# Cross-attention followed by a product-key expert feed-forward layer

A Trainium2 kernel in raw Bass, and a series of changes to it. Each change is traced through the code, then its result is given.

The first phase runs `SLOTS` attention slots, and in its later slots the vector engine also chooses experts for the first `NA` of 16 token tiles; all engines then meet at `phase`. The second phase walks slots -1 to 8 of 16 steps each, with slots 2 to 5 traced once in a two-pass `Fori`. There the vector engine builds one-hots in `oh` and `oj`, gpsimd multiplies `oj` by token weights into `ow`, and the tensor engine forms coefficients, hidden values and outputs, while the remaining tiles are chosen in between. SP stores each chosen tile to `tok_d` and loads it back into one of four `tokT` buffers. Semaphores order everything: counters such as `oh_rdy`, `ow_rdy` and `c_mm` between engines, and `Steps`, with a count kept in Python, inside one engine.

## The inputs

The reference program's inputs, by name, type and shape:

~~~text
x: float32 [4, 512, 256]
ctx_1024: float32 [4, 512, 256]
L0_xattn_Wq: float32 [256, 256]
L0_xattn_bq: float32 [256]
L0_xattn_Wk: float32 [256, 256]
L0_xattn_bk: float32 [256]
L0_xattn_Wv: float32 [256, 256]
L0_xattn_bv: float32 [256]
L0_xattn_Wo: float32 [256, 256]
L0_xattn_bo: float32 [256]
L0_ffn_norm_w: float32 [256]
L0_ffn_wq: float32 [256, 2048]
L0_ffn_keys: float32 [8, 64, 2, 128]
L0_ffn_expert_down: float32 [4096, 256]
L0_ffn_expert_up: float32 [4096, 256]
~~~

## The kernel

This version passes the check below. Parts that the changes do not touch are left out, as marked.

~~~python
import numpy as np
import concourse.bass as bass
from concourse import mybir
from contextlib import ExitStack
F32 = mybir.dt.float32
BF16 = mybir.dt.bfloat16
I32 = mybir.dt.int32
U32 = mybir.dt.uint32
ALU = mybir.AluOpType
ACT = mybir.ActivationFunctionType
AX = mybir.AxisListType
B, S, D = 4, 512, 256
NT = B * S
P = 128
KD = D // P
H, DK = 16, 16
HG = 4
NG = B * H // HG
TB = S // P
NSLOT = 6
QPART = (0, 0, 1, 1, 0, 2)
KPART = (0, 1, 0, 1, 2, 0)
SK = NSLOT * DK
MR = 2
EPS = 1e-5
FH, NK, TOPK = 8, 64, 16
NE = NK * NK
HP = FH * 2
JL = NE // P
TILES = NT // P
CH = 2
TC = CH * P
TK = 16
BPT = P // TK
ROWS = [TOPK // (a + 1) for a in range(TOPK)]
NC = sum(ROWS)
SEGS = []
# ... lines 38 to 42 left out
GONE = float(np.float32(-3.0e38))
PBITS, LOW = 25, 6
class Arena:
    def __init__(self, tensor, words):
        self.tensor, self.words, self.at = tensor, words, 0
    def take(self, words, dt=F32):
        a = self.at
        self.at += (words + 7) // 8 * 8
        assert self.at <= self.words, self.at
        v = self.tensor[:, a:a + words]
        return v if dt == F32 else v.bitcast(dt)
def build(nc, x, ctx_in, Wq, bq, Wk, bk, Wv, bv, Wo, bo, norm_w, wq, keys, down, up, out):
    ctx = ExitStack()
    with ctx:
        def sem(name):
            return ctx.enter_context(nc.semaphore(name))
        parts_d = nc.dram_tensor("parts_d", (B, 2, 3, D, S), BF16, kind="Internal").ap()
        mrow_d = nc.dram_tensor("mrow_d", (NG, MR * HG, S), BF16, kind="Internal").ap()
        x1_d = nc.dram_tensor("x1_d", (NT, D), F32, kind="Internal").ap()
        xn_d = nc.dram_tensor("xn_d", (P, KD, NT + P), F32, kind="Internal").ap()
        downT_d = nc.dram_tensor("downT_d", (P, KD, JL, P), F32, kind="Internal").ap()
        tok_d = nc.dram_tensor("tok_d", (TILES * P, 5 * P), BF16, kind="Internal").ap()
        WORDS = 53200
        mem = Arena(ctx.enter_context(nc.sbuf_tensor("mem", [P, WORDS], F32)), WORDS)
        psum = [ctx.enter_context(nc.psum_tensor(f"bank{i}", [P, 512], F32)) for i in range(8)]
# ... lines 68 to 131 left out
        kyT = mem.take(2 * NK).rearrange("p (c n) -> p c n", c=2)
        mem.at = mark
        downT = mem.take(KD * JL * P).rearrange("p (k j e) -> p k j e", k=KD, j=JL)
        up_sb = mem.take(JL * D).rearrange("p (j d) -> p j d", j=JL)
        iota = mem.take(P * TK // 2, BF16).rearrange("p (c t) -> p c t", c=P)
        coef = [mem.take(JL * TC).rearrange("p (j t) -> p j t", j=JL) for _ in range(2)]
        xm = [mem.take(KD * TC).rearrange("p (k t) -> p k t", k=KD) for _ in range(2)]
        oh = [mem.take(P * TK // 2, BF16).rearrange("p (c t) -> p c t", c=P) for _ in range(2)]
        oj = [mem.take(JL * TK // 2, BF16).rearrange("p (c t) -> p c t", c=JL) for _ in range(2)]
        ow = [mem.take(3 * JL * TK // 2, BF16).rearrange("p (w c t) -> p w c t", w=3, c=JL) for _ in range(2)]
        gm = [mem.take(2 * TC).rearrange("p (j t) -> p j t", j=2) for _ in range(4)]
        tokT = [mem.take(5 * P // 2, BF16).rearrange("p (c t) -> p c t", c=5) for _ in range(4)]
        outT = mem.take(KD * TC).rearrange("p (k t) -> p k t", k=KD)
        xr = mem.take(CH * D).rearrange("p (t d) -> p t d", t=CH)
        SLOTS = NG + 5
        NA = 6
        TASKS = ([("search", h) for h in range(FH)] + [("candidates", 0)] + [("choose", s) for s in range(4)] +
                 [("keys", 0)] + [("extract", s) for s in range(4)])
        def spread(n_tiles, first, steps):
            n = n_tiles * len(TASKS)
            return [(first + t * (steps - first) // n, t // len(TASKS), *TASKS[t % len(TASKS)]) for t in range(n)]
        def choice_start(tile):
            return 2 * HG + 2 * tile
        choice = {}
        for _t in range(NA):
            for _s, _, _kind, _i in spread(1, 5, 32):
                choice.setdefault((choice_start(_t) + _s // 16, _s % 16), []).append((_t, _kind, _i))
        before = [(0, "xT", (0, 0)), (0, "xT", (0, 1)), (0, "cT", (0, 0)), (0, "cT", (0, 1)), (0, "proj", (0, 0)),
                  (0, "proj", (0, 1)), (0, "proj", (0, 2)), (0, "proj", (0, 3)), (0, "v", (0, 0)), (0, "v", (0, 1))]
        plan = []
        for g in range(SLOTS):
# ... lines 163 to 178 left out
            if g % 2 == 0 and g >= choice_start(0):
                tile = (g - choice_start(0)) // 2
                if tile < NA:
                    ev += [(1, "sim", (tile, 0)), (2, "sim", (tile, 1))]
                if 1 <= tile <= NA:
                    ev.append((6, "tok", tile - 1))
            if g < JL // 2:
                ev.append((7, "down", g))
            if g < HP // 2:
# ... lines 188 to 192 left out
        def place(name, index):
            e = order[(name, index)]
            return e % 2, e // 2, psum[6 + e % 2]
        def wait_taken(eng, name, index):
            bank, n, _ = place(name, index)
            eng.wait_ge(misc_read[bank], n + 1)
        def wait_filled(eng, name, index):
            bank, n, ps = place(name, index)
            eng.wait_ge(misc_full[bank], n + 1)
            return ps, misc_read[bank]
        consts = sem("consts")
        w_ld = sem("w_ld")
        x_ld = [sem(f"x_ld{i}") for i in range(3)]
        c_ld = [sem(f"c_ld{i}") for i in range(2)]
        ln_stat = sem("ln_stat")
        ln_rstd = sem("ln_rstd")
        ln_out = sem("ln_out")
        split = sem("split")
        part_wr = [sem(f"part_wr{i}") for i in range(4)]
        st_ld = [sem(f"st_ld{i}") for i in range(4)]
        mr_wr = [sem(f"mr_wr{i}") for i in range(2)]
        mr_ld = [sem(f"mr_ld{i}") for i in range(4)]
        s_full = sem("s_full")
        s_max = sem("s_max")
        mp_done = sem("mp_done")
        t_full = sem("t_full")
        p_ready = sem("p_ready")
        pv_done = sem("pv_done")
        o_ev = sem("o_ev")
        nrm = sem("nrm")
        e_stat = sem("e_stat")
        e_scale = sem("e_scale")
        e_fin = sem("e_fin")
        e_out = sem("e_out")
# ... lines 227 to 232 left out
        HBN = 8
# ... lines 234 to 242 left out
        sim_ev = sem("sim_ev")
        dve_step = sem("dve_step")
        pool_step = sem("pool_step")
        st1 = sem("st1")
        cix = sem("cix")
        key = sem("key")
        dec_w = sem("dec_w")
        dec = sem("dec")
        wsp = sem("wsp")
        tok_mm = sem("tok_mm")
        tok_ev = sem("tok_ev")
        tok_wr = sem("tok_wr")
        tokT_ld = [sem(f"tokT_ld{i}") for i in range(4)]
        oh_rdy = sem("oh_rdy")
        ow_rdy = sem("ow_rdy")
        c_mm = sem("c_mm")
        c_ev = sem("c_ev")
        g_mm = sem("g_mm")
        g_act = sem("g_act")
        m_rdy = sem("m_rdy")
        o_mm = sem("o_mm")
        ot_ev = sem("ot_ev")
        fin_mm = sem("fin_mm")
        fin_add = sem("fin_add")
        out_wr = sem("out_wr")
        def sim_filled(eng, tile):
            if isinstance(tile, int) and tile < NA:
                if tile >= 0:
                    wait_filled(eng, "sim", (tile, 1))
            else:
                eng.wait_ge(sim_mm, tile * 2 - (2 * NA - 2))
        def sim_taken(eng, tile):
            if isinstance(tile, int) and tile < NA:
                wait_taken(eng, "sim", (tile, 0))
                wait_taken(eng, "sim", (tile, 1))
            else:
                eng.wait_ge(sim_ev, tile * 2 - (2 * NA - 2))
        def tok_filled(eng, tile):
            if isinstance(tile, int) and tile < NA:
                if tile >= 0:
                    wait_filled(eng, "tok", tile)
            else:
                eng.wait_ge(tok_mm, tile - (NA - 1))
        def at_least(eng, s, value):
            if isinstance(value, int) and value <= 0:
                return
            eng.wait_ge(s, value)
        class Steps:
            def __init__(self, eng, s):
                self.eng, self.s, self.n = eng, s, 0
            def count(self, instruction):
                instruction.then_inc(self.s, 1)
                self.n += 1
                return self.n
            def after(self, n):
                self.eng.wait_ge(self.s, n)
            def all(self):
                if self.n:
                    self.after(self.n)
            def restart(self):
                if self.n:
                    self.after(self.n)
                    self.eng.sem_clear(self.s)
                    self.n = 0
        def runs(eng, run):
            run(-1, 1, NA, 1, -1)
            run(0, 2, NA + 1, 3, 0)
            with eng.Fori(0, 2) as i:
                run(i * 2 + 2, 2, i * 3 + (NA + 4), 3, None)
            run(6, 1, TILES, 0, 6)
            run(7, 1, TILES, 0, 7)
            run(8, 1, TILES, 0, 8)
        def on(k, lo, hi):
            return k is None or lo <= k <= hi
        def walk(k0, n_slots, t0, n_tiles, kk0):
            tasks = spread(n_tiles, 0, 16 * n_slots)
            turned = t0 - 2 if kk0 in (None, 0, 6) else t0 - 1
            for x in range(16 * n_slots):
                sl = x // 16
                kk = None if kk0 is None else kk0 + sl
                par = (0 if kk0 is None else kk0) + sl
                now = {"tasks": [(t0 + t, kind, i) for s, t, kind, i in tasks if s == x],
                       "fetch": [t0 + (t + 1) for s, t, kind, i in tasks if s == x and (kind, i) == ("search", 4)],
                       "mult": [(t0 + (t + 1), x - s) for s, t, kind, i in tasks
                                if x - s in (0, 1) and (kind, i) == ("choose", 3)],
                       "turn": [t0 + t for s, t, kind, i in tasks if s + 3 == x and (kind, i) == ("extract", 3)]}
                if x == 2 and kk0 in (None, 0, 6):
                    now["turn"].insert(0, t0 - 1)
                if now["turn"]:
                    turned = now["turn"][-1]
                now["turned"] = turned
                yield x % 16, k0 + sl, par % 2, kk, now
        def back(k, par, kk, q, lag):
            q -= lag
            if q >= 0:
                return k, par, kk, q
            return k - 1, 1 - par, None if kk is None else kk - 1, q + 16
        block = ctx.enter_context(nc.Block())
        @block.sync
        def _(sp):
# ... lines 343 to 351 left out
            def load_x(b):
                if b >= 3:
                    wait_taken(sp, "o", (b - 3, 1))
                sp.dma_start(x_sb[b % 3], x[b].rearrange("(t p) d -> p t d", p=P)).then_inc(x_ld[b % 3], 16)
                if b >= 2:
                    wait_taken(sp, "cT", (b - 2, 1))
                sp.dma_start(c_sb[b % 2], ctx_in[b].rearrange("(t p) d -> p t d", p=P)).then_inc(c_ld[b % 2], 16)
            def store_parts(b, n):
                sp.wait_ge(split, 4 * (4 * b + n + 1))
                dst = parts_d[b, n % 2, :, (n // 2) * P:(n // 2 + 1) * P, :].rearrange("c p t -> p c t")
                sp.dma_start(dst, part[n % 2]).then_inc(part_wr[n], 16)
            def load_stacks(g):
                b, r = g // HG, g % HG
                for n in (2 * (r // 2), 2 * (r // 2) + 1):
                    sp.wait_ge(part_wr[n], 16 * (b + 1))
                if g >= 4:
                    sp.wait_ge(pv_done, 4 * (g - 3))
                for w, (dst, pick) in enumerate(((qst, QPART), (kst, KPART))):
                    for s, c in enumerate(pick):
                        src = parts_d[b, w, c, r * HG * DK:(r + 1) * HG * DK, :].rearrange("(h d) t -> d h t", d=DK)
                        sp.dma_start(dst[g % 4][s * DK:(s + 1) * DK], src).then_inc(st_ld[g % 4], 16)
            def relay_max(g):
                wait_taken(sp, "max", g)
                sp.dma_start(mrow_d[g], mrow[g % 2][0:MR * HG, :]).then_inc(mr_wr[g % 2], 16)
                sp.wait_ge(mr_wr[g % 2], 16 * (g // 2 + 1))
                sp.dma_start(qst[g % 4][SK:SK + MR], mrow_d[g].rearrange("(c h) t -> c h t", c=MR)).then_inc(mr_ld[g % 4], 16)
# ... lines 378 to 389 left out
            def store_half(b, e):
                n = 2 * b + e
                rows = slice(b * S + e * TC, b * S + (e + 1) * TC)
                sp.wait_ge(e_out, 2 * (n + 1))
                sp.dma_start(x1_d[rows, :].rearrange("(t p) d -> p t d", p=P), x1[e]).then_inc(x1_wr[e], 16)
                wait_taken(sp, "yT", (b, e))
                sp.dma_start(xn_d[:, :, rows], xnT[e]).then_inc(xn_wr[e], 16)
                if n == HBN - 1:
                    sp.dma_start(xn_d[:, :, NT:NT + P], xnT[e][:, :, TC - P:TC]).then_inc(xn_wr[e], 16)
            def load_sim_input(tile):
                if not isinstance(tile, int) or tile > 0:
                    sim_filled(sp, tile - 1)
                sp.dma_start(xs, xn_d[:, :, bass.ds(tile * P, P)]).then_inc(xs_ld, 16)
            def store_choice(tile):
                if isinstance(tile, int) and tile < NA:
                    wait_taken(sp, "tok", tile)
                else:
                    sp.wait_ge(tok_ev, tile - (NA - 1))
                sp.dma_start(tok_d[bass.ds(tile * P, P), :], tokS.rearrange("p c t -> p (c t)")).then_inc(tok_wr, 16)
            load_x(0)
# ... lines 410 to 415 left out
            for g in range(SLOTS):
# ... lines 417 to 427 left out
                if r == 3 and b >= 1:
                    store_half(b - 1, 0)
                    store_half(b - 1, 1)
                if g < JL // 2:
                    wait_taken(sp, "down", g)
                    sp.dma_start(downT_d[:, :, 2 * g:2 * g + 2, :], dT[g % 2]).then_inc(dT_wr[g % 2], 16)
                tile = (g + 1 - choice_start(0)) // 2
                if g == choice_start(tile) - 1 and 0 <= tile < NA:
                    for e in range(2):
                        sp.wait_ge(xn_wr[e], 16 * (tile // TB + 1))
                    load_sim_input(tile)
                if g == choice_start(tile) and 1 <= tile <= NA:
                    store_choice(tile - 1)
            for s in (*x1_wr, xn_wr[0]):
                sp.wait_ge(s, 16 * B)
            sp.wait_ge(xn_wr[1], 16 * (B + 1))
            for s in dT_wr:
                sp.wait_ge(s, 16 * (JL // 4))
            sp.wait_ge(tok_wr, 16 * NA)
            sp.sem_inc(phase, 1)
            sp.wait_ge(phase, 5)
            def load_choice(tile, r):
                if isinstance(tile, int):
                    at_least(sp, ow_rdy, (tile - 3) * BPT)
                sp.wait_ge(tok_wr, (tile + 1) * 16)
                sp.dma_start(tokT[r].rearrange("p c t -> p (c t)"), tok_d[bass.ds(tile * P, P), :]).then_inc(tokT_ld[r], 16)
            load_choice(0, 0)
            load_sim_input(NA)
            load_choice(1, 1)
            JQ = JL // 4
            for i in range(4):
                sp.dma_start(downT[:, :, i * JQ:(i + 1) * JQ, :], downT_d[:, :, i * JQ:(i + 1) * JQ, :]).then_inc(dt_ld[i], 16)
            for i in range(4):
                src = up.rearrange("(p j) d -> p j d", j=JL)[:, i * JQ:(i + 1) * JQ, :]
                sp.dma_start(up_sb[:, i * JQ:(i + 1) * JQ, :], src).then_inc(up_ld[i], 16)
            def run(*where):
                for q, k, par, kk, now in walk(*where):
                    if q == 0 and on(kk, 1, 8):
                        at_least(sp, out_wr, (k - 1) * 16)
                        sp.dma_start(xr, x1_d[bass.ds((k - 1) * TC, TC), :].rearrange("(t p) d -> p t d", p=P))\
                          .then_inc(xr_ld, 16)
                    if q == 2 and on(kk, -1, 6):
                        at_least(sp, g_mm, k * 16)
                        sp.dma_start(xm[1 - par], xn_d[:, :, bass.ds((k + 1) * TC, TC)]).then_inc(xm_ld[1 - par], 16)
                    for tile in now["turn"]:
                        store_choice(tile)
                    for tile in now["fetch"]:
                        load_sim_input(tile)
                    if q == 6 and on(kk, 1, 8):
                        sp.wait_ge(fin_add, k)
                        dst = out.rearrange("b s d -> (b s) d")[bass.ds((k - 1) * TC, TC), :]
                        sp.dma_start(dst.rearrange("(t p) d -> p t d", p=P), xr).then_inc(out_wr, 16)
                    if q == 6 and on(kk, 0, 6):
                        load_choice(k * 2 + 3, 3 if par == 0 else 1)
                    if q == 15 and on(kk, -1, 5):
                        load_choice(k * 2 + 4, 0 if par == 0 else 2)
            runs(sp, run)
            sp.wait_ge(out_wr, 8 * 16)
        @block.gpsimd
        def _(pool):
# ... lines 488 to 506 left out
            def candidate_numbers(u):
                at_least(pool, st1, (u + 1) * FH)
                at_least(pool, key, u)
                if isinstance(u, int) and u == 0:
                    pool.wait_ge(pcd, 1)
                steps.all()
                ii = i16
                n0 = steps.count(nc.gpsimd.tensor_tensor(i64, ii[:, :, 0, :], k64.unsqueeze(2).to_broadcast([P, FH, TOPK]),
                                                         ALU.mult))
                steps.after(n0)
                for a, rows, n, at in SEGS:
                    o = cidx[:, :, at:at + rows * n].rearrange("p h (a b) -> p h a b", a=rows)
                    i0 = i64[:, :, a:a + rows].unsqueeze(3).to_broadcast([P, FH, rows, n])
                    i1 = ii[:, :, 1, 0:n].unsqueeze(2).to_broadcast([P, FH, rows, n])
                    if rows == 1:
                        o, i0, i1 = o[:, :, 0, :], i0[:, :, 0, :], i1[:, :, 0, :]
                    steps.count(nc.gpsimd.tensor_tensor(o, i0, i1, ALU.add))
                steps.all()
                nc.gpsimd.tensor_tensor(cidx, cidx, pcode, ALU.add).then_inc(cix, 1)
            def weight_parts(v):
                w, c = wf, tok
                pool.wait_ge(dec_w, v + 1)
                tok_filled(pool, v - 1)
                steps.all()
                n = steps.count(nc.gpsimd.tensor_tensor(c[:, 2, :], w, one.to_broadcast([P, P]), ALU.mult))
                steps.after(n)
                n = steps.count(nc.gpsimd.tensor_tensor(wres, w, c[:, 2, :], ALU.subtract))
                steps.after(n)
                n = steps.count(nc.gpsimd.tensor_copy(c[:, 3, :], wres))
                steps.after(n)
                nc.gpsimd.tensor_tensor(c[:, 4, :], wres, c[:, 3, :], ALU.subtract).then_inc(wsp, 1)
            def first_rstd(b):
                pool.wait_ge(ln_stat, 8 * (b + 1))
                nc.gpsimd.tensor_scalar(rstd[0], mv[:, :, 1], EPS, None, ALU.add).then_inc(ln_rstd, 1)
                pool.wait_ge(ln_rstd, 2 * b + 1)
                nc.gpsimd.tensor_tensor(rstd[1], rstd[0], half, ALU.pow).then_inc(ln_rstd, 1)
            def split_projection(b, n):
# ... lines 544 to 546 left out
                if b or n >= 2:
                    pool.wait_ge(part_wr[(n + 2) % 4], 16 * (b if n < 2 else b + 1))
                nc.gpsimd.tensor_copy(c[:, 0, :], f).then_inc(split, 1)
                pool.wait_ge(split, 4 * e + 1)
# ... lines 551 to 555 left out
            def second_scale(n):
# ... lines 557 to 559 left out
                if n:
                    pool.wait_ge(e_out, 2 * n)
                nc.gpsimd.tensor_scalar(a, mve[:, :, 1], EPS, None, ALU.add).then_inc(e_scale, 1)
                pool.wait_ge(e_scale, base + 1)
                nc.gpsimd.tensor_tensor(r, a, half[:, 0:CH], ALU.pow).then_inc(e_scale, 1)
                pool.wait_ge(e_scale, base + 2)
                nc.gpsimd.tensor_tensor(v1, mve[:, :, 1], r, ALU.mult).then_inc(e_scale, 1)
                pool.wait_ge(e_scale, base + 3)
                nc.gpsimd.tensor_tensor(v2, v1, r, ALU.mult).then_inc(e_scale, 1)
                pool.wait_ge(e_scale, base + 4)
                nc.gpsimd.tensor_scalar(v3, v2, EPS, None, ALU.add).then_inc(e_scale, 1)
                pool.wait_ge(e_scale, base + 5)
                nc.gpsimd.tensor_tensor(v2, v3, half[:, 0:CH], ALU.pow).then_inc(e_scale, 1)
                pool.wait_ge(e_scale, base + 6)
                nc.gpsimd.tensor_tensor(s2, v2, r, ALU.mult).then_inc(e_fin, 1)
            first_rstd(0)
            for n in range(4):
                split_projection(0, n)
            for g in range(SLOTS):
                b, r = g // HG, g % HG
                tile = (g - choice_start(0)) // 2
                ends = g == choice_start(tile) + 1 and 0 <= tile < NA
                if r == 0 and b + 1 < B:
                    first_rstd(b + 1)
                if ends:
                    steps.restart()
                    candidate_numbers(tile)
                if r == 1 and b + 1 < B:
# ... lines 588 to 594 left out
            pool.wait_ge(e_fin, 2 * B)
            pool.sem_inc(phase, 1)
            pool.wait_ge(phase, 5)
            numbers = coef[0].rearrange("p j t -> p (j t)")[:, 0:P * TK].bitcast(I32).rearrange("p (c t) -> p c t", c=P)
            nc.gpsimd.iota(numbers, pattern=[[1, P], [0, TK]], base=0, channel_multiplier=0).then_inc(iconst, 1)
            pool.wait_ge(iconst, 1)
            nc.gpsimd.tensor_copy(iota, numbers).then_inc(iconst, 1)
            def weigh(c, par, q):
                pool.wait_ge(oh_rdy, c * 2 + 2)
                at_least(pool, c_mm, c - 1)
                i0 = oj[q % 2].unsqueeze(1).to_broadcast([P, 3, JL, TK])
                t0 = q % BPT * TK
                i1 = tokT[2 * (1 - par) + q // BPT][:, 2:5, t0:t0 + TK].unsqueeze(2).to_broadcast([P, 3, JL, TK])
                nc.gpsimd.tensor_tensor(ow[q % 2], i0, i1, ALU.mult).then_inc(ow_rdy, 1)
            def run(*where):
                steps.restart()
                for q, k, par, kk, now in walk(*where):
                    for tile, kind, i in now["tasks"]:
                        if kind == "candidates":
                            candidate_numbers(tile)
                    if on(kk, -1, 6):
                        weigh((k + 1) * 16 + q, par, q)
                    for tile, kind, i in now["tasks"]:
                        if (kind, i) == ("extract", 3):
                            weight_parts(tile)
            runs(pool, run)
        @block.scalar
        def _(act):
            act.wait_ge(w_ld, 12 * 16)
            def take(name, index):
                if name in ("o", "oT"):
                    return
                ps, done = wait_filled(act, name, index)
                if name in ("xT", "cT"):
                    b, e = index
                    dst = xT if name == "xT" else cT
                    src = ps[:, :].rearrange("p (k t) -> p k t", k=KD)
                    nc.scalar.copy(dst[:, :, e * TC:(e + 1) * TC], src).then_inc(done, 1)
                elif name == "proj":
                    b, n = index
                    if b or n >= 2:
                        act.wait_ge(split, 4 * (4 * b + n - 1))
                    nc.scalar.activation(proj[n % 2], ps[:, :], ACT.Identity, bias=bqk[:, n % 2, n // 2:n // 2 + 1])\
                      .then_inc(done, 1)
                elif name == "v":
                    b, e = index
                    if b >= 2:
# ... lines 642 to 647 left out
                    i.then_inc(done, 1)
                elif name == "max":
                    if index >= 2:
                        act.wait_ge(mr_wr[index % 2], 16 * (index // 2))
                    nc.scalar.copy(mrow[index % 2][0:MR * HG, :], ps[0:MR * HG, 0:S // 2].bitcast(BF16)).then_inc(done, 1)
                elif name == "aT":
                    b, e = index
                    src = ps[:, :].rearrange("p (k t) -> p k t", k=KD)
                    nc.scalar.copy(aT[:, :, e * TC:(e + 1) * TC], src).then_inc(done, 1)
                elif name == "yT":
                    b, e = index
                    if b >= 1:
# ... lines 660 to 690 left out
            def probabilities(g, i):
                n = 16 * g + i
                quad, hh = 4 * g + i // HG, i % HG
                act.wait_ge(t_full, n + 1)
                if quad >= 3 and hh == 0:
                    act.wait_ge(pv_done, quad - 2)
                nc.scalar.activation(p_sb[quad % 3][:, hh, :], psum[3 + n % 2][:, :], ACT.Exp, scale=DK ** -0.5)\
                  .then_inc(p_ready, 1)
# ... lines 699 to 715 left out
            def take_sim(tile, n):
                act.wait_ge(sim_mm, tile * 2 - (2 * NA - 1 - n))
                if n == 0:
                    at_least(act, st1, tile * FH)
                nc.scalar.copy(sim[:, n * 512:(n + 1) * 512], psum[0][:, :]).then_inc(sim_ev, 1)
            def take_tok(tile):
                tok_filled(act, tile)
                act.wait_ge(tok_wr, tile * 16)
                nc.scalar.copy(tokS, psum[1][:, 0:5 * P // 2].bitcast(BF16).rearrange("p (c t) -> p c t", c=5))\
                  .then_inc(tok_ev, 1)
            def gelu(g, q):
                act.wait_ge(g_mm, g + 1)
                at_least(act, o_mm, g - 3)
                nc.scalar.activation(gm[q % 4], psum[4 + q % 2][:, :].rearrange("p (j t) -> p j t", j=2), ACT.Gelu)\
                  .then_inc(g_act, 1)
            def take_coef(k, par, q):
                act.wait_ge(c_mm, (k + 1) * 16 + (q + 1))
                if q == 0:
                    at_least(act, m_rdy, k * 16)
                src = psum[2 + q % 2][:, :].rearrange("p (t j) -> p j t", j=JL)
                nc.scalar.copy(coef[1 - par][:, :, q * TK:(q + 1) * TK], src).then_inc(c_ev, 1)
            def take_out(k):
                act.wait_ge(o_mm, k * 16)
                for c in range(KD):
                    i = nc.scalar.copy(outT[:, c, :], psum[6 + c][:, 0:TC])
                i.then_inc(ot_ev, 1)
            take_sim(NA, 0)
            take_sim(NA, 1)
            def run(*where):
                for q, k, par, kk, now in walk(*where):
                    if on(kk, 0, 7):
                        gelu(k * 16 + q, q)
                    k1, p1, kk1, q1 = back(k, par, kk, q, 1)
                    if on(kk1, -1, 6):
                        take_coef(k1, p1, q1)
                    if q == 2 and on(kk, 1, 8):
                        take_out(k)
                    for tile in now["turn"]:
                        take_tok(tile)
                    for tile, n in now["mult"]:
                        take_sim(tile, n)
            runs(act, run)
        @block.vector
        def _(dve):
# ... lines 760 to 769 left out
            def first_norm_apply(b):
                dve.wait_ge(ln_rstd, 2 * (b + 1))
                dve.wait_ge(ln_stat, 8 * (b + 1))
                if b:
                    wait_filled(dve, "xT", (b - 1, 1))
                for t in range(TB):
                    nc.vector.tensor_scalar(xn_sb[:, t, :], x_sb[b % 3][:, t, :], mv[:, t, 0:1], rstd[1][:, t:t + 1],
                                            ALU.subtract, ALU.mult).then_inc(ln_out, 1)
            def max_parts(g):
                m, n = mpart[g % 2], nmx[g % 2]
# ... lines 780 to 815 left out
            def second_norm(b, e):
                n = 2 * b + e
                dve.wait_ge(e_fin, n + 1)
                dve.wait_ge(e_stat, 4 * (n + 1))
                if b:
                    wait_filled(dve, "yT", (b - 1, e))
                for t in range(CH):
                    nc.vector.tensor_scalar(y_sb[e][:, t, :], x1[e][:, t, :], mve[:, t, 0:1], chain[5][:, t:t + 1],
                                            ALU.subtract, ALU.mult).then_inc(e_out, 1)
            dve.wait_ge(econst, 4)
            nc.vector.tensor_scalar(pcode, pcode, PBITS, None, ALU.logical_shift_left).then_inc(pcd, 1)
            def bits(ap):
                return ap.bitcast(I32)
# ... lines 829 to 919 left out
            def choose_experts(tile, kind, i):
                if kind == "search":
                    search(tile, i)
                elif kind == "candidates":
                    candidates()
                elif kind == "choose":
                    choose(i)
                elif kind == "keys":
                    make_keys(tile)
                else:
                    extract(i)
                    if i == 3:
                        decode(tile)
            first_norm(0)
            first_norm_apply(0)
            for g in range(SLOTS):
                b, r = g // HG, g % HG
                for i in range(16):
# ... lines 938 to 953 left out
                        second_norm(b - 1, (i - 13) // 2)
                    for tile, kind, n in choice.get((g, i), []):
                        if (kind, n) == ("search", 0):
                            steps.restart()
                        choose_experts(tile, kind, n)
            dve.wait_ge(e_out, 4 * B)
            dve.sem_inc(phase, 1)
            dve.wait_ge(phase, 5)
            def one_hots(k, par, kk, q):
                c, r = (k + 1) * 16 + q, 2 * (1 - par) + q // BPT
                if kk == -1 and q == 0:
                    dve.wait_ge(iconst, 2)
                if q % BPT == 0:
                    dve.wait_ge(tokT_ld[r], ((k + 1) * 2 + q // BPT) * 4 + (16 - 4 * r))
                at_least(dve, c_mm, c - 1)
                at_least(dve, ow_rdy, c - 1)
                t0 = q % BPT * TK
                tt = tokT[r]
                nc.vector.tensor_tensor(oj[q % 2], tt[:, 1:2, t0:t0 + TK].to_broadcast([P, JL, TK]), iota[:, 0:JL, :],
                                        ALU.is_equal).then_inc(oh_rdy, 1)
                nc.vector.tensor_tensor(oh[q % 2], tt[:, 0:1, t0:t0 + TK].to_broadcast([P, P, TK]), iota,
                                        ALU.is_equal).then_inc(oh_rdy, 1)
            def weigh_hidden(k, par, q):
                dve.wait_ge(g_act, k * 16 + (q + 1))
                if q == 0:
                    dve.wait_ge(c_ev, (k + 1) * 16)
                nc.vector.tensor_tensor(gm[q % 4], gm[q % 4], coef[par][:, 2 * q:2 * q + 2, :], ALU.mult)\
                  .then_inc(m_rdy, 1)
            def add_residual(k):
                dve.wait_ge(fin_mm, k)
                dve.wait_ge(xr_ld, k * 16)
                nc.vector.tensor_tensor(xr, psum[1][:, :].rearrange("p (t d) -> p t d", t=CH), xr, ALU.add)\
                  .then_inc(fin_add, 1)
            def run(*where):
                steps.restart()
                for q, k, par, kk, now in walk(*where):
                    k1, p1, kk1, q1 = back(k, par, kk, q, 1)
                    if on(kk1, 0, 7):
                        weigh_hidden(k1, p1, q1)
                    if on(kk, -1, 6):
                        one_hots(k, par, kk, q)
                    for task in now["tasks"]:
                        choose_experts(*task)
                    if q == 4 and on(kk, 1, 8):
                        add_residual(k)
            runs(dve, run)
        @block.tensor
        def _(pe):
            def mm(o, l, r, first=True, last=True):
                return nc.tensor.matmul(o, l, r, start=first, stop=last)
            def turn(o, i, ident):
                return nc.tensor.transpose(o, i, ident)
            def event(name, index):
                bank, n, ps = place(name, index)
                if n:
                    pe.wait_ge(misc_read[bank], n)
                if name in ("xT", "cT"):
                    b, e = index
                    if name == "xT":
                        pe.wait_ge(ln_out, 4 * (b + 1))
                    else:
                        pe.wait_ge(c_ld[b % 2], 16 * (b // 2 + 1))
                    src = xn_sb if name == "xT" else c_sb[b % 2]
                    for k in range(KD):
                        for t in range(CH):
                            last = turn(ps[:, k * TC + t * P:k * TC + (t + 1) * P],
                                        src[:, e * CH + t, k * P:(k + 1) * P], identf)
                elif name == "proj":
                    b, n4 = index
                    wait_taken(pe, "cT" if n4 % 2 else "xT", (b, 0))
                    wait_taken(pe, "cT" if n4 % 2 else "xT", (b, 1))
                    w, src = (Wk_sb, cT) if n4 % 2 else (Wq_sb, xT)
                    for k in range(KD):
                        last = mm(ps[:, :], w[:, k, n4 // 2 * P:(n4 // 2 + 1) * P], src[:, k, :], k == 0, k == KD - 1)
                elif name == "v":
                    b, e = index
                    wait_taken(pe, "cT", (b, e))
                    for t in range(CH):
# ... lines 1032 to 1034 left out
                        last = mm(o, ones[0:1, :], brow[0:1, 0:D], False, True)
                elif name == "max":
                    g = index
                    pe.wait_ge(mp_done, 3 * (g + 1))
# ... lines 1039 to 1107 left out
            def scores(g, i):
                n = 16 * g + i
                if i == 0:
                    pe.wait_ge(st_ld[g % 4], 2 * NSLOT * 16 * (g // 4 + 1))
                if n >= 3:
                    pe.wait_ge(s_max, n - 2)
                hh, t = i // TB, i % TB
                mm(psum[n % 3][:, :], qst[g % 4][0:SK, hh, t * P:(t + 1) * P], kst[g % 4][0:SK, hh, :]).then_inc(s_full, 1)
            def turned_scores(g, i):
                n = 16 * g + i
                if i == 0:
                    pe.wait_ge(mr_ld[g % 4], 16 * (g // 4 + 1))
                if n >= 2:
                    pe.wait_ge(p_ready, n - 1)
                t, hh = i // HG, i % HG
                mm(psum[3 + n % 2][:, :], kst[g % 4][0:SK + MR, hh, t * P:(t + 1) * P], qst[g % 4][0:SK + MR, hh, :])\
                    .then_inc(t_full, 1)
# ... lines 1125 to 1155 left out
            def similarities(tile, n):
                if n == 0:
                    pe.wait_ge(xs_ld, tile * 16 + 16)
                at_least(pe, sim_ev, tile * 2 + (n - 2 * NA))
                for k in range(KD):
                    last = mm(psum[0][:, :], xs[:, k, :], wqk[:, k, n * 512:(n + 1) * 512], k == 0, k == KD - 1)
                last.then_inc(sim_mm, 1)
            def turn_numbers(tile, k, q):
                pe.wait_ge(dec, tile + 1)
                pe.wait_ge(wsp, tile + 1)
                at_least(pe, tok_ev, tile - NA)
                at_least(pe, fin_add, k - 1 if q <= 3 else k)
                psb = psum[1][:, 0:5 * P // 2].bitcast(BF16)
                for c in range(5):
                    last = turn(psb[:, c * P:(c + 1) * P], tok[:, c, :], identb)
                last.then_inc(tok_mm, 1)
            def coefficients(k, q):
                c = (k + 1) * 16 + q
                pe.wait_ge(oh_rdy, c * 2 + 2)
                pe.wait_ge(ow_rdy, c + 1)
                at_least(pe, c_ev, c - 1)
                for t in range(TK):
                    for w in range(3):
                        last = mm(psum[2 + q % 2][:, t * JL:(t + 1) * JL], oh[q % 2][:, :, t], ow[q % 2][:, w, :, t],
                                  w == 0, w == 2)
                last.then_inc(c_mm, 1)
            def hidden(k, kk, par, q):
                if kk == 0 and q % 4 == 0:
                    pe.wait_ge(dt_ld[q // 4], 16)
                if q == 0:
                    pe.wait_ge(xm_ld[par], (k - par) * 8 + 16)
                at_least(pe, g_act, k * 16 + (q - 1))
                for j in range(2):
                    for c in range(KD):
                        last = mm(psum[4 + q % 2][:, j * TC:(j + 1) * TC], downT[:, c, 2 * q + j, :], xm[par][:, c, :],
                                  c == 0, c == KD - 1)
                last.then_inc(g_mm, 1)
            def output(k, kk, q):
                if kk == 0 and q % 4 == 0:
                    pe.wait_ge(up_ld[q // 4], 16)
                if q == 0:
                    at_least(pe, ot_ev, k)
                pe.wait_ge(m_rdy, k * 16 + (q + 1))
                for j in range(2):
# ... lines 1200 to 1203 left out
            def turn_output(k, turned):
                pe.wait_ge(ot_ev, k)
                at_least(pe, tok_ev, turned - (NA - 1))
                at_least(pe, fin_add, k - 1)
                for t in range(CH):
                    for c in range(KD):
                        last = turn(psum[1][:, t * D + c * P:t * D + (c + 1) * P], outT[:, c, t * P:(t + 1) * P], identf)
                last.then_inc(fin_mm, 1)
            similarities(NA, 0)
            similarities(NA, 1)
            def run(*where):
                for q, k, par, kk, now in walk(*where):
                    if on(kk, 0, 7):
                        hidden(k, kk, par, q)
                    k1, p1, kk1, q1 = back(k, par, kk, q, 1)
                    if on(kk1, -1, 6):
                        coefficients(k1, q1)
                    k2, p2, kk2, q2 = back(k, par, kk, q, 2)
                    if on(kk2, 0, 7):
                        output(k2, kk2, q2)
                    for tile in now["turn"]:
                        turn_numbers(tile, k, q)
                    if q == 3 and on(kk, 1, 8):
                        turn_output(k, now["turned"])
                    for tile, n in now["mult"]:
                        similarities(tile, n)
            runs(pe, run)
_INS = ["x", "ctx_1024", "L0_xattn_Wq", "L0_xattn_bq", "L0_xattn_Wk", "L0_xattn_bk", "L0_xattn_Wv", "L0_xattn_bv",
        "L0_xattn_Wo", "L0_xattn_bo", "L0_ffn_norm_w", "L0_ffn_wq", "L0_ffn_keys", "L0_ffn_expert_down",
        "L0_ffn_expert_up"]
def kernel(**inputs):
# ... lines 1235 to 1238 left out
    for name in _INS:
        a = np.ascontiguousarray(inputs[name])
        arrays[f"in_{name}"] = a
        args.append(nc.dram_tensor(f"in_{name}", a.shape, mybir.dt.from_np(a.dtype), kind="ExternalInput").ap())
    out = nc.dram_tensor("out_0", (B, S, D), F32, kind="ExternalOutput").ap()
# ... lines 1244 to 1247 left out
~~~

## The check

Each version is built for the chip and then run in the instruction-level simulator with its race detector on. The run must end, and the outputs must be finite and agree with the reference within bounds. A version can fail by a data race (a PSUM bank conflict among them), a semaphore race, a deadlock, NaN or inf, wrong values, a read of memory that it has not written, or a refusal by the build. The simulator fills memory that was never written with NaN and refuses most reads of bytes that still belong to an earlier tile.

## Change 1, to the kernel above

~~~diff
--- before.py
+++ after.py
@@ -144,7 +144,7 @@
         outT = mem.take(KD * TC).rearrange("p (k t) -> p k t", k=KD)
         xr = mem.take(CH * D).rearrange("p (t d) -> p t d", t=CH)
         SLOTS = NG + 5
-        NA = 6
+        NA = 5
         TASKS = ([("search", h) for h in range(FH)] + [("candidates", 0)] + [("choose", s) for s in range(4)] +
                  [("keys", 0)] + [("extract", s) for s in range(4)])
         def spread(n_tiles, first, steps):
@@ -208,6 +208,7 @@
         ln_rstd = sem("ln_rstd")
         ln_out = sem("ln_out")
         split = sem("split")
+        split_own = sem("split_own")
         part_wr = [sem(f"part_wr{i}") for i in range(4)]
         st_ld = [sem(f"st_ld{i}") for i in range(4)]
         mr_wr = [sem(f"mr_wr{i}") for i in range(2)]
@@ -255,6 +256,7 @@
         tokT_ld = [sem(f"tokT_ld{i}") for i in range(4)]
         oh_rdy = sem("oh_rdy")
         ow_rdy = sem("ow_rdy")
+        ow_own = sem("ow_own")
         c_mm = sem("c_mm")
         c_ev = sem("c_ev")
         g_mm = sem("g_mm")
~~~

The change lowers `NA`, the number of tiles chosen before the second phase, from 6 to 5 and declares two semaphores, `split_own` and `ow_own`. Two things are to be checked: whether the waits on `sim_mm`, `sim_ev`, `tok_mm` and `tok_ev` offset by `NA` match the increments made, and whether the tiles that `runs` hands out after the first `NA` include every tile that `load_choice` waits for.

`similarities` adds 2 to `sim_mm` per tile from tile `NA` on, and `tile * 2 - (2 * NA - 2)` gives 2 for tile 5; `sim_ev` follows the same rule. `tok_mm` and `tok_ev` gain 1 per tile, and `tile - (NA - 1)` gives 1 for tile 5. The offsets follow `NA`, so the first place holds.

`runs` still hands out 1, 3 and twice 3 tiles: 5, 6 to 8, 9 to 11, 12 to 14. In the second `Fori` pass, `spread(3, 0, 32)` puts `("extract", 3)` of tile 12 at step 17*32//54 = 10 and of tile 13 at 35*32//54 = 20. SP's `store_choice` follows three steps later, at x = 13 and x = 23. In slot 5, `q == 6` is x = 22, where SP calls `load_choice(k * 2 + 3)`, tile 13, and waits for `tok_wr` to reach 14*16.

Only tiles 0 to 12 are stored by then, 13*16. The missing store is SP's own next step, so SP waits for itself; `tokT_ld` stops, then `one_hots`, then gpsimd and the tensor engine on `oh_rdy`. Tile 15 is never chosen either, but its load comes later, in slot 6.

Verdict: it deadlocks.

Result: the version deadlocked.

~~~text
DeadlockException: Deadlock detected!
simulate(): machine quiescent with 6 timeline(s) still parked — deadlock:
  Core 0: SP waits for an instruction of its own.
  The program has branches, so an instruction said to be still to come may never run.
  Core 0: SP is stuck at I-17637 (FusedRegOps, just before kernel.py:455): tok_wr (Sem180) is 208 and must be >= 224. SP I-654 (DMACopy, kernel.py:410) adds 16 on each pass of its loop, and SP is stuck in that loop at I-17637; 3 more instructions would add to it.
  Core 0: PE is stuck at I-15893 (RegisterAlu, just before kernel.py:1005): oh_rdy (Sem185) is 208 and must be >= 210. DVE I-7554 (TensorTensor, kernel.py:974) adds 1 on each pass of its loop, and DVE is stuck in that loop at I-8515; 95 more instructions would add to it.
[cut]
~~~

## Change 2, to the kernel above

~~~diff
--- before.py
+++ after.py
@@ -255,6 +255,7 @@
         tokT_ld = [sem(f"tokT_ld{i}") for i in range(4)]
         oh_rdy = sem("oh_rdy")
         ow_rdy = sem("ow_rdy")
+        ow_own = sem("ow_own")
         c_mm = sem("c_mm")
         c_ev = sem("c_ev")
         g_mm = sem("g_mm")
@@ -283,6 +284,15 @@
                     wait_filled(eng, "tok", tile)
             else:
                 eng.wait_ge(tok_mm, tile - (NA - 1))
+        OWN = [q for q in range(16) if q % 3 == 2]
+        def block_weighed(eng, c):
+            if isinstance(c, int) and c in OWN:
+                eng.wait_ge(ow_own, OWN.index(c) + 1)
+            elif isinstance(c, int) and c < 16:
+                if c >= 0:
+                    eng.wait_ge(ow_rdy, c + 1 - sum(o < c for o in OWN))
+            else:
+                eng.wait_ge(ow_rdy, c + (1 - len(OWN)))
         def at_least(eng, s, value):
             if isinstance(value, int) and value <= 0:
                 return
@@ -607,16 +617,17 @@
                 i1 = tokT[2 * (1 - par) + q // BPT][:, 2:5, t0:t0 + TK].unsqueeze(2).to_broadcast([P, 3, JL, TK])
                 nc.gpsimd.tensor_tensor(ow[q % 2], i0, i1, ALU.mult).then_inc(ow_rdy, 1)
             def run(*where):
-                steps.restart()
                 for q, k, par, kk, now in walk(*where):
                     for tile, kind, i in now["tasks"]:
                         if kind == "candidates":
                             candidate_numbers(tile)
-                    if on(kk, -1, 6):
+                    if on(kk, -1, 6) and not (kk == -1 and q in OWN):
                         weigh((k + 1) * 16 + q, par, q)
                     for tile, kind, i in now["tasks"]:
                         if (kind, i) == ("extract", 3):
                             weight_parts(tile)
+                steps.restart()
+            steps.restart()
             runs(pool, run)
         @block.scalar
         def _(act):
@@ -966,13 +977,18 @@
                 if q % BPT == 0:
                     dve.wait_ge(tokT_ld[r], ((k + 1) * 2 + q // BPT) * 4 + (16 - 4 * r))
                 at_least(dve, c_mm, c - 1)
-                at_least(dve, ow_rdy, c - 1)
+                block_weighed(dve, c - 2)
                 t0 = q % BPT * TK
                 tt = tokT[r]
                 nc.vector.tensor_tensor(oj[q % 2], tt[:, 1:2, t0:t0 + TK].to_broadcast([P, JL, TK]), iota[:, 0:JL, :],
                                         ALU.is_equal).then_inc(oh_rdy, 1)
                 nc.vector.tensor_tensor(oh[q % 2], tt[:, 0:1, t0:t0 + TK].to_broadcast([P, P, TK]), iota,
                                         ALU.is_equal).then_inc(oh_rdy, 1)
+                if kk == -1 and q in OWN:
+                    dve.wait_ge(oh_rdy, c * 2 + 1)
+                    i0 = oj[q % 2].unsqueeze(1).to_broadcast([P, 3, JL, TK])
+                    i1 = tt[:, 2:5, t0:t0 + TK].unsqueeze(2).to_broadcast([P, 3, JL, TK])
+                    nc.vector.tensor_tensor(ow[q % 2], i0, i1, ALU.mult).then_inc(ow_own, 1)
             def weigh_hidden(k, par, q):
                 dve.wait_ge(g_act, k * 16 + (q + 1))
                 if q == 0:
@@ -985,7 +1001,6 @@
                 nc.vector.tensor_tensor(xr, psum[1][:, :].rearrange("p (t d) -> p t d", t=CH), xr, ALU.add)\
                   .then_inc(fin_add, 1)
             def run(*where):
-                steps.restart()
                 for q, k, par, kk, now in walk(*where):
                     k1, p1, kk1, q1 = back(k, par, kk, q, 1)
                     if on(kk1, 0, 7):
@@ -996,6 +1011,8 @@
                         choose_experts(*task)
                     if q == 4 and on(kk, 1, 8):
                         add_residual(k)
+                steps.restart()
+            steps.restart()
             runs(dve, run)
         @block.tensor
         def _(pe):
@@ -1172,7 +1189,7 @@
             def coefficients(k, q):
                 c = (k + 1) * 16 + q
                 pe.wait_ge(oh_rdy, c * 2 + 2)
-                pe.wait_ge(ow_rdy, c + 1)
+                block_weighed(pe, c)
                 at_least(pe, c_ev, c - 1)
                 for t in range(TK):
                     for w in range(3):
~~~

The change lets the vector engine weigh the `OWN` blocks of the first slot, counted on `ow_own`, and moves `steps.restart()` on both engines to before `runs` and the end of each `run`. Two things are to be checked: whether the unchanged `ow_rdy` wait in `load_choice` is reachable and covers every reader of `tokT[r]`, and whether `block_weighed` names the right count for every block.

Tile T is loaded into `tokT[T % 4]`, whose last reader is block (T-3)*8-1. The `OWN` blocks 2, 5, 8, 11, 14 no longer add to `ow_rdy`, so the targets 8, 16, 24 and 96 for tiles 4, 5, 6 and 15 are reached by blocks 10, 20, 28 and 100. All lie past the last reader, none needs the tile being loaded, and 123 increments come in all. Block 10's compares wait for block 8's `ow_own`, and block 16's for block 14's, so the vector products on the old tiles have ended too. Inside `Fori`, `tile` is no int; there `g_mm` at `k * 16` stands behind `coefficients` of block 16k+13, past the old tile's last block, 16k+7.

`block_weighed` asks 3 for block 3 (blocks 0, 1, 3), 11 for block 15, 12 for block 16 and c-4 from there on; -2 and -1 wait for nothing. gpsimd skips exactly the blocks that the vector engine multiplies, so each `ow` block has one writer, which on either engine waits for `c_mm` c-1 before it reuses the buffer. The restarts before `runs` and at each `run`'s end leave every `run` at zero.

Verdict: it passes the check.

Result: the version passed the check.

## Change 3, on top of change 2

This one passes the check and is taken as given; some later changes start from it.

~~~diff
--- before.py
+++ after.py
@@ -144,7 +144,7 @@
         outT = mem.take(KD * TC).rearrange("p (k t) -> p k t", k=KD)
         xr = mem.take(CH * D).rearrange("p (t d) -> p t d", t=CH)
         SLOTS = NG + 5
-        NA = 6
+        NA = 5
         TASKS = ([("search", h) for h in range(FH)] + [("candidates", 0)] + [("choose", s) for s in range(4)] +
                  [("keys", 0)] + [("extract", s) for s in range(4)])
         def spread(n_tiles, first, steps):
@@ -316,9 +316,9 @@
                     self.n = 0
         def runs(eng, run):
             run(-1, 1, NA, 1, -1)
-            run(0, 2, NA + 1, 3, 0)
+            run(0, 2, NA + 1, 4, 0)
             with eng.Fori(0, 2) as i:
-                run(i * 2 + 2, 2, i * 3 + (NA + 4), 3, None)
+                run(i * 2 + 2, 2, i * 3 + (NA + 5), 3, None)
             run(6, 1, TILES, 0, 6)
             run(7, 1, TILES, 0, 7)
             run(8, 1, TILES, 0, 8)
@@ -458,7 +458,8 @@
             sp.wait_ge(phase, 5)
             def load_choice(tile, r):
                 if isinstance(tile, int):
-                    at_least(sp, ow_rdy, (tile - 3) * BPT)
+                    block_weighed(sp, (tile - 3) * BPT - 1)
+                    block_weighed(sp, (tile - 3) * BPT - 2)
                 sp.wait_ge(tok_wr, (tile + 1) * 16)
                 sp.dma_start(tokT[r].rearrange("p c t -> p (c t)"), tok_d[bass.ds(tile * P, P), :]).then_inc(tokT_ld[r], 16)
             load_choice(0, 0)
@@ -1001,6 +1002,7 @@
                 nc.vector.tensor_tensor(xr, psum[1][:, :].rearrange("p (t d) -> p t d", t=CH), xr, ALU.add)\
                   .then_inc(fin_add, 1)
             def run(*where):
+                steps.restart()
                 for q, k, par, kk, now in walk(*where):
                     k1, p1, kk1, q1 = back(k, par, kk, q, 1)
                     if on(kk1, 0, 7):
~~~

## Change 4, on top of change 3

~~~diff
--- before.py
+++ after.py
@@ -618,6 +618,7 @@
                 i1 = tokT[2 * (1 - par) + q // BPT][:, 2:5, t0:t0 + TK].unsqueeze(2).to_broadcast([P, 3, JL, TK])
                 nc.gpsimd.tensor_tensor(ow[q % 2], i0, i1, ALU.mult).then_inc(ow_rdy, 1)
             def run(*where):
+                steps.restart()
                 for q, k, par, kk, now in walk(*where):
                     for tile, kind, i in now["tasks"]:
                         if kind == "candidates":
@@ -627,8 +628,6 @@
                     for tile, kind, i in now["tasks"]:
                         if (kind, i) == ("extract", 3):
                             weight_parts(tile)
-                steps.restart()
-            steps.restart()
             runs(pool, run)
         @block.scalar
         def _(act):
~~~

The change moves gpsimd's `steps.restart()` from the end of `run` and from before `runs` to the head of `run`. Two things are to be checked: whether the count that the restart waits for inside the `Fori` body is the one `pool_step` reaches on each pass, and whether steps counted in the first phase are cleared before `candidate_numbers` uses `steps` in the first `run`.

On gpsimd each tile counts 4 + len(`SEGS`) steps: `n0`, one add per entry of `SEGS`, and three in `weight_parts`. `restart` waits for `self.n`, a Python number fixed when the call is traced. At the head of the `Fori` body that number is what `run(0, 2, NA + 1, 4, 0)` left: four tiles, 4*(4 + len(`SEGS`)). Pass one finds exactly that in `pool_step`, clears it and counts three tiles. Pass two executes the same wait for four tiles while `pool_step` holds 3*(4 + len(`SEGS`)). Only gpsimd's own steps add to `pool_step`, and the next ones stand behind this wait, so gpsimd waits for itself.

The second place holds: the head of the first `run` waits for the steps of the first phase, traced in straight line, and clears them.

With gpsimd parked before slot 4, block 80 is never weighed. `coefficients` of block 80 waits for `ow_rdy`, `c_mm` stays at 80, and `one_hots` of block 82 and, on ACT, `take_coef` of block 80 wait for `c_mm` 81. Without those engines SP's next `store_choice` finds no new `tok_ev`. Every engine is parked: a deadlock.

Verdict: it deadlocks.

Result: the version deadlocked.

~~~text
DeadlockException: Deadlock detected!
simulate(): machine quiescent with 5 timeline(s) still parked — deadlock:
  Core 0: PL waits for an instruction of its own.
  The program has branches, so an instruction said to be still to come may never run.
  Core 0: PL is stuck at I-1505 (ISA, kernel.py:315): pool_step (Sem170) is 33 and must be >= 44. PL I-1558 (TensorTensor, kernel.py:525) adds 1 on each pass of its loop, and PL is stuck in that loop at I-1505; 32 more instructions would add to it.
  Core 0: PE is stuck at I-14530 (RegisterAlu, just before kernel.py:1021): ow_rdy (Sem185) is 75 and must be >= 76. PL I-1520 (TensorTensor, kernel.py:619) adds 1 on each pass of its loop, and PL is stuck in that loop at I-1505; 47 more instructions would add to it.
[cut]
~~~

## Change 5, on top of change 3

~~~diff
--- before.py
+++ after.py
@@ -458,8 +458,7 @@
             sp.wait_ge(phase, 5)
             def load_choice(tile, r):
                 if isinstance(tile, int):
-                    block_weighed(sp, (tile - 3) * BPT - 1)
-                    block_weighed(sp, (tile - 3) * BPT - 2)
+                    at_least(sp, ow_rdy, (tile - 3) * BPT)
                 sp.wait_ge(tok_wr, (tile + 1) * 16)
                 sp.dma_start(tokT[r].rearrange("p c t -> p (c t)"), tok_d[bass.ds(tile * P, P), :]).then_inc(tokT_ld[r], 16)
             load_choice(0, 0)
@@ -1002,7 +1001,6 @@
                 nc.vector.tensor_tensor(xr, psum[1][:, :].rearrange("p (t d) -> p t d", t=CH), xr, ALU.add)\
                   .then_inc(fin_add, 1)
             def run(*where):
-                steps.restart()
                 for q, k, par, kk, now in walk(*where):
                     k1, p1, kk1, q1 = back(k, par, kk, q, 1)
                     if on(kk1, 0, 7):
~~~

The change makes `load_choice` wait for `ow_rdy` to reach `(tile - 3) * BPT` instead of using `block_weighed`, and removes the `steps.restart()` at the head of the vector `run`. Two things are to be checked: whether that `ow_rdy` target is reachable and covers all reads of `tokT[r]`, the `OWN` blocks included, and whether `dve_step` starts every `Fori` pass from zero.

gpsimd skips blocks 2, 5, 8, 11 and 14, so `ow_rdy` reaches 8 with block 10, 16 with block 20, 24 with block 28 and 96 with block 100, out of 123 in all. These are the targets for tiles 4, 5, 6 and 15, whose buffers were last read by blocks 7, 15, 23 and 95. SP waits in slot 0 at q = 15, slot 1 at q = 6 and 15, and slot 6 at q = 6; the four blocks belong to slot -1 q = 10, slot 0 q = 4 and 12, and slot 5 q = 4, on tiles 1, 2, 3 and 12, all loaded before. The targets are reachable. Block 10's compares wait for `ow_own` of block 8, and block 16's for block 14, so the vector reads of the old tiles have ended. In `Fori` the tile is no int, and `g_mm` at `k * 16` stands behind `coefficients` of block 16k+13, past the last old reader, 16k+7.

On the vector engine `restart` still stands before `runs` and at each `run`'s end. The removed call always found `n` at 0 and emitted nothing. The loop body begins at zero and clears its three tiles' steps, so both passes start alike.

Verdict: it passes the check.

Result: the version passed the check.

## Change 6, on top of change 3

~~~diff
--- before.py
+++ after.py
@@ -618,6 +618,7 @@
                 i1 = tokT[2 * (1 - par) + q // BPT][:, 2:5, t0:t0 + TK].unsqueeze(2).to_broadcast([P, 3, JL, TK])
                 nc.gpsimd.tensor_tensor(ow[q % 2], i0, i1, ALU.mult).then_inc(ow_rdy, 1)
             def run(*where):
+                steps.restart()
                 for q, k, par, kk, now in walk(*where):
                     for tile, kind, i in now["tasks"]:
                         if kind == "candidates":
@@ -627,8 +628,6 @@
                     for tile, kind, i in now["tasks"]:
                         if (kind, i) == ("extract", 3):
                             weight_parts(tile)
-                steps.restart()
-            steps.restart()
             runs(pool, run)
         @block.scalar
         def _(act):
@@ -1013,8 +1012,6 @@
                         choose_experts(*task)
                     if q == 4 and on(kk, 1, 8):
                         add_residual(k)
-                steps.restart()
-            steps.restart()
             runs(dve, run)
         @block.tensor
         def _(pe):
~~~

The change leaves both gpsimd and the vector engine with one `steps.restart()` in the second phase, at the head of `run`, and removes those at its end and before `runs`. Two things are to be checked: whether the restart in the `Fori` body waits for a count that `pool_step` and `dve_step` reach on both passes, and whether the restarts after the loop wait for the steps counted in its last pass.

`restart` waits for `self.n` as it stood in Python when the call was traced, and the `Fori` body is traced once. With one call at the head of `run`, the loop's call carries the count of `run(0, 2, NA + 1, 4, 0)`, four tiles. gpsimd counts 4 + len(`SEGS`) steps a tile (`n0`, the `SEGS` adds, three in `weight_parts`); the vector engine takes each tile through the same 18 entries of `TASKS`, V steps a tile.

Pass one finds four tiles' steps, clears, and counts three tiles. Pass two waits again for 4*(4 + len(`SEGS`)) and 4V, while `pool_step` holds 3*(4 + len(`SEGS`)) and `dve_step` holds 3V. Each semaphore is raised only by the engine that waits, from instructions behind that wait, so both engines wait for themselves.

The call after the loop was traced with three tiles' steps, which is what a last pass would leave; that place is right but never reached. Parked before slot 4, the vector engine gives no compares for block 80, `coefficients` waits for `oh_rdy`, ACT waits for `c_mm`, and SP waits for `tok_ev`. All engines stand still: a deadlock.

Verdict: it deadlocks.

Result: the version deadlocked.

~~~text
DeadlockException: Deadlock detected!
simulate(): machine quiescent with 5 timeline(s) still parked — deadlock:
  Core 0: DVE waits for an instruction of its own.
  The program has branches, so an instruction said to be still to come may never run.
  Core 0: DVE is stuck at I-7863 (ISA, kernel.py:315): dve_step (Sem169) is 507 and must be >= 676. DVE I-7904 (Max, kernel.py:848) adds 1 on each pass of its loop, and DVE is stuck in that loop at I-7863; 506 more instructions would add to it.
  Core 0: PL is stuck at I-1505 (ISA, kernel.py:315): pool_step (Sem170) is 33 and must be >= 44. PL I-1558 (TensorTensor, kernel.py:525) adds 1 on each pass of its loop, and PL is stuck in that loop at I-1505; 32 more instructions would add to it.
[cut]
~~~

## Change 7, on top of change 2

~~~diff
--- before.py
+++ after.py
@@ -458,7 +458,8 @@
             sp.wait_ge(phase, 5)
             def load_choice(tile, r):
                 if isinstance(tile, int):
-                    at_least(sp, ow_rdy, (tile - 3) * BPT)
+                    block_weighed(sp, (tile - 3) * BPT - 1)
+                    block_weighed(sp, (tile - 3) * BPT - 2)
                 sp.wait_ge(tok_wr, (tile + 1) * 16)
                 sp.dma_start(tokT[r].rearrange("p c t -> p (c t)"), tok_d[bass.ds(tile * P, P), :]).then_inc(tokT_ld[r], 16)
             load_choice(0, 0)
~~~

The change replaces the `ow_rdy` wait in `load_choice` by two `block_weighed` calls, for the last two blocks of the tile that last used `tokT[r]`. Two things are to be checked: whether those two blocks being weighed implies that every earlier read of `tokT[r]` on both engines has ended, and whether `block_weighed` gives a reachable count for each integer argument, negative ones and `OWN` blocks included.

For tile T the two calls name blocks b = (T-3)*8-1 and b-1. `weigh` of block b runs only after `oh_rdy` reaches 2b+2, so every compare through b has ended, and after `c_mm` reaches b-1. The Trainium skill's page "TensorE: Matmul & The Clock Gate" states that matmuls complete in program order, so `coefficients` of blocks 0 to b-2 are done, and each of those waited through `block_weighed(pe, c)` for its own product, gpsimd's or the vector engine's. Blocks b-1 and b are the two waited for directly. No read of the old `tokT[r]` remains on either engine.

Integer tiles are 0 to 6 and 15. Tiles 0 to 3 give arguments from -26 to -1, which are not in `OWN`, fall under `c < 16`, and emit no wait. Tile 4 gives block 7, `ow_rdy` 8-2 = 6, and block 6, 5. Tile 5 gives block 15, 16-5 = 11, and block 14, the last of `OWN`, `ow_own` 5. Tile 6 gives 19 and 18, tile 15 gives 91 and 90. `ow_own` ends at 5 and `ow_rdy` at 123, and each named block lies earlier in the walk than its load, so every wait is met.

Verdict: it passes the check.

Result: the version passed the check.

## Change 8, on top of change 7

~~~diff
--- before.py
+++ after.py
@@ -622,13 +622,11 @@
                     for tile, kind, i in now["tasks"]:
                         if kind == "candidates":
                             candidate_numbers(tile)
-                    if on(kk, -1, 6) and not (kk == -1 and q in OWN):
+                    if on(kk, -1, 6):
                         weigh((k + 1) * 16 + q, par, q)
                     for tile, kind, i in now["tasks"]:
                         if (kind, i) == ("extract", 3):
                             weight_parts(tile)
-                steps.restart()
-            steps.restart()
             runs(pool, run)
         @block.scalar
         def _(act):
~~~

The change makes gpsimd call `weigh` for every block of slots -1 to 6 and removes both `steps.restart()` calls of its second phase. Two things are to be checked: whether the `pool_step` values that `candidate_numbers` and `weight_parts` wait for are right on both `Fori` passes, and whether each `ow[q % 2]` block has one writer and `ow_rdy` counts as `block_weighed` assumes.

Without a restart, gpsimd's Python count grows from the first phase through every `run`. Call it N at the loop. In the body `candidate_numbers` waits for N+1 after its `n0`, which is right on pass one. That pass leaves `pool_step` at N + 3*(4 + len(`SEGS`)), so on pass two the same waits are met at once and the `SEGS` adds no longer wait for `i64`. That is a fault, but one of slot 4.

An earlier one lies in slot -1. In `one_hots` the condition `kk == -1 and q in OWN` still holds for block 2: the vector engine waits for `oh_rdy` 5 and multiplies into `ow[0]`, counted on `ow_own`. gpsimd now weighs block 2 too, into the same `ow[0]`, after `oh_rdy` 6 and `c_mm` 1. The first counts the block's two compares, issued ahead of the vector product; the second counts block 0. Nothing on gpsimd waits for `ow_own`, so the two writes are unordered: a data race.

`ow_rdy` also runs ahead of `block_weighed` from there, so block 3's count of 3 arrives with block 2. Block 2 precedes both other faults.

Verdict: it fails with a data race.

Result: the version failed with a data race.

~~~text
RaceCondition: Single-core race (core 0)
WRITE(mem) without proper synchronization with prior op WRITE(mem) which is DVE instruction #1565, but this WRITE is only synchronized with DVE instructions through #1564.
Prior Instruction I-6461 : DVE TensorTensor wait:S[oh_rdy]>=5 out=[dt.bfloat16@mem_set+91760:[[106400, 128], [1, 1536]]] in=[dt.bfloat16@mem_set+90736:[[106400, 128], [0, 3], [1, 512]], dt.bfloat16@mem_set+99216:[[106400, 128], [128, 3], [0, 32], [1, 16]]] op=AluOpType.mult  update:S[ow_own]++1
Current Instruction I-1283 :  PL TensorTensor wait:S[c_mm]>=1 out=[dt.bfloat16@mem_set+91760:[[106400, 128], [1, 1536]]] in=[dt.bfloat16@mem_set+90736:[[106400, 128], [0, 3], [1, 512]], dt.bfloat16@mem_set+99216:[[106400, 128], [128, 3], [0, 32], [1, 16]]] op=AluOpType.mult  update:S[ow_rdy]++1
~~~

## Change 9, on top of change 3

~~~diff
--- before.py
+++ after.py
@@ -627,8 +627,6 @@
                     for tile, kind, i in now["tasks"]:
                         if (kind, i) == ("extract", 3):
                             weight_parts(tile)
-                steps.restart()
-            steps.restart()
             runs(pool, run)
         @block.scalar
         def _(act):
@@ -1002,7 +1000,6 @@
                 nc.vector.tensor_tensor(xr, psum[1][:, :].rearrange("p (t d) -> p t d", t=CH), xr, ALU.add)\
                   .then_inc(fin_add, 1)
             def run(*where):
-                steps.restart()
                 for q, k, par, kk, now in walk(*where):
                     k1, p1, kk1, q1 = back(k, par, kk, q, 1)
                     if on(kk1, 0, 7):
~~~

The change removes both `steps.restart()` calls from gpsimd's second phase and the one at the head of the vector `run`, leaving the vector engine's others in place. Two things are to be checked: whether `dve_step` and its count start every `run` and `Fori` pass from zero, and whether the `pool_step` values waited for in the `Fori` body order gpsimd's dependent steps on both passes.

The vector engine keeps `steps.restart()` before `runs` and at the end of `run`. Each of its runs starts with count and `dve_step` at zero, the loop body clears its own three tiles, and the removed call at the head always found `n` at 0. The first place holds.

gpsimd has no restart left in the second phase. Its Python count, N at the loop, includes the last first-phase tile and five more. In the body `candidate_numbers` counts the multiply into `i64` as n0 = N+1, and `steps.after(n0)` waits for N+1 before the `SEGS` adds read `i64`. Pass one climbs from N, so the wait holds. Pass one adds 3*(4 + len(`SEGS`)), so on pass two `pool_step` is already above N+1. The preceding `steps.all()` passes as well, and the first add reads `i64` with no order against the multiply: a data race.

The Trainium skill's page "GPSIMD Engine Reference" states that a core starts the next instruction once its own share is done; these steps stay inside each core's partitions, so that page shows no stale read here. The race detector requires the wait all the same.

Verdict: it fails with a data race.

Result: the version failed with a data race.

~~~text
RaceCondition: Single-core race (core 0)
READ(mem) without proper synchronization with prior op WRITE(mem) which is Pool instruction #399, but this READ is only synchronized with Pool instructions through #397.
Prior Instruction I-1555 :  PL TensorTensor wait:S[pool_step]>=66 out=[dt.int32@mem_set+4032:[[53200, 128], [1, 128]]] in=[dt.int32@mem_set+3776:[[53200, 128], [32, 8], [1, 16]], dt.int32@mem_set+4176:[[53200, 128], [0, 8], [0, 16]]] op=AluOpType.mult  update:S[pool_step]++1
Current Instruction I-1557 :  PL TensorTensor wait:S[pool_step]>=67 out=[dt.int32@mem_set+5912:[[53200, 128], [50, 8], [1, 16]]] in=[dt.int32@mem_set+4032:[[53200, 128], [16, 8], [0, 16]], dt.int32@mem_set+3792:[[53200, 128], [32, 8], [1, 16]]] op=AluOpType.add  update:S[pool_step]++1
~~~
